# Slice-token sums computed already transposed, with the norm applied after the token projection; two constant tables in bf16 and a separate buffer for the sorted rows

A Trainium2 kernel in Tile, reviewed for correctness before it was run.

## The reference

~~~python
import numpy as np
import jax
import jax.numpy as jnp
def _softmax(x, axis=-1):
    return jax.nn.softmax(x, axis=axis)
def _gelu(x):
    return jax.nn.gelu(x, approximate=True)
def _silu(x):
    return jax.nn.silu(x)
def _sigmoid(x):
    return jax.nn.sigmoid(x)
def _layernorm(x, axis=-1, eps=1e-5):
    m = jnp.mean(x, axis=axis, keepdims=True)
    v = jnp.var(x, axis=axis, keepdims=True)
    return (x - m) / jnp.sqrt(v + eps)
def _scatter_add(tgt, idx, src, axis=0):
    return tgt.at[idx].add(src)
def _segment_sum(src, seg, n):
    return jax.ops.segment_sum(src, seg, n)
kernel_name = 'mk_adj_ffn_d1_adj_256_0109b4'
def setup_inputs(seed: int = 0):
    np.random.seed(seed)
    _w = jnp.asarray
    def _rec_inputs():
        import jax
        import jax.numpy as jnp
        _gk = jax.random.key(seed)
        x = -0.0002928 + 1 * jax.random.normal(jax.random.fold_in(_gk, 1), (32, 512, 256), jnp.float32)
        _a = jax.random.bernoulli(jax.random.fold_in(_gk, 2), 0.015625, (512, 512))
        adj = _a.astype(jnp.int32)
        return x, adj
    x, adj = _rec_inputs()
    def _L0_gnn_setup():
        import jax, jax.numpy as jnp
        import numpy as np
        ALPHA = 0.2
        NEG_INF = -9000000000000000.0
        def _gat(inp, adj_mask, W, a):
            h = jnp.matmul(inp, W)
            F_ = h.shape[-1]
            f1 = jnp.matmul(h, a[:F_, 0])
            f2 = jnp.matmul(h, a[F_:, 0])
            e = jax.nn.leaky_relu(f1[:, :, None] + f2[:, None, :], ALPHA)
            if adj_mask is not None:
                e = jnp.where(adj_mask[None, :, :] > 0, e, NEG_INF)
            att = jax.nn.softmax(e, axis=2)
            h_prime = jnp.einsum('bij,bjf->bif', att, h)
            return jax.nn.elu(h_prime)
        key = jax.random.key(seed)
        ks = jax.random.split(key, 10)
        B, N, Fin, H, O = (16, 1024, 256, 512, 256)
        def xavier(k, shape):
            fan_in, fan_out = (shape[0], shape[-1])
            bound = 1.414 * np.sqrt(6.0 / (fan_in + fan_out))
            return jax.random.uniform(k, shape, jnp.float32, -bound, bound)
        return {'x': jax.random.normal(ks[0], (B, N, Fin), jnp.float32), 'adj': jax.random.randint(ks[1], (N, N), 0, 2, jnp.int32), 'mlp1_w': xavier(ks[2], (Fin, H)), 'mlp1_b': jnp.zeros((H,), jnp.float32), 'mlp2_w': xavier(ks[3], (H, O)), 'mlp2_b': jnp.zeros((O,), jnp.float32), 'W_fc': xavier(ks[4], (H, H)), 'a_fc': xavier(ks[5], (2 * H, 1)), 'W_hand': xavier(ks[6], (O, O)), 'a_hand': xavier(ks[7], (2 * O, 1))}
    _L0_gnn_all = _L0_gnn_setup()
    _L0_gnn_in = {k: v for k, v in _L0_gnn_all.items() if k in ('mlp1_w', 'mlp1_b', 'mlp2_w', 'mlp2_b', 'W_fc', 'a_fc', 'W_hand', 'a_hand', )}
    del _L0_gnn_all
    def _L0_ffn_setup():
        import jax, jax.numpy as jnp
        import numpy as np
        DIM = 256
        H = 8
        D = 64
        G = 64
        INNER = H * D
        SCALE = D ** (-0.5)
        key = jax.random.key(seed)
        ks = jax.random.split(key, 12)
        B, N = (4, 16384)
        x = jax.random.normal(ks[0], (B, N, DIM), dtype=jnp.float32)
        s = lambda fan_in: 1.0 / np.sqrt(fan_in)
        W_fx = jax.random.normal(ks[1], (DIM, INNER), dtype=jnp.float32) * s(DIM)
        b_fx = jnp.zeros((INNER,), dtype=jnp.float32)
        W_x = jax.random.normal(ks[2], (DIM, INNER), dtype=jnp.float32) * s(DIM)
        b_x = jnp.zeros((INNER,), dtype=jnp.float32)
        A = jax.random.normal(ks[3], (G, D), dtype=jnp.float32)
        Q, _ = jnp.linalg.qr(A.T)
        W_slice = Q[:, :G].astype(jnp.float32)
        b_slice = jnp.zeros((G,), dtype=jnp.float32)
        W_q = jax.random.normal(ks[4], (D, D), dtype=jnp.float32) * s(D)
        W_k = jax.random.normal(ks[5], (D, D), dtype=jnp.float32) * s(D)
        W_v = jax.random.normal(ks[6], (D, D), dtype=jnp.float32) * s(D)
        W_out = jax.random.normal(ks[7], (INNER, DIM), dtype=jnp.float32) * s(INNER)
        b_out = jnp.zeros((DIM,), dtype=jnp.float32)
        temperature = jnp.ones((1, H, 1, 1), dtype=jnp.float32) * 0.5
        return {'x': x, 'W_fx': W_fx, 'b_fx': b_fx, 'W_x': W_x, 'b_x': b_x, 'W_slice': W_slice, 'b_slice': b_slice, 'W_q': W_q, 'W_k': W_k, 'W_v': W_v, 'W_out': W_out, 'b_out': b_out, 'temperature': temperature}
    _L0_ffn_all = _L0_ffn_setup()
    _L0_ffn_in = {k: v for k, v in _L0_ffn_all.items() if k in ('W_fx', 'b_fx', 'W_x', 'b_x', 'W_slice', 'b_slice', 'W_q', 'W_k', 'W_v', 'W_out', 'b_out', 'temperature', )}
    del _L0_ffn_all
    return {
        "x": x,
        "adj": adj,
        "L0_gnn_mlp1_w": _L0_gnn_in["mlp1_w"],
        "L0_gnn_mlp1_b": _L0_gnn_in["mlp1_b"],
        "L0_gnn_mlp2_w": _L0_gnn_in["mlp2_w"],
        "L0_gnn_mlp2_b": _L0_gnn_in["mlp2_b"],
        "L0_gnn_W_fc": _L0_gnn_in["W_fc"],
        "L0_gnn_a_fc": _L0_gnn_in["a_fc"],
        "L0_gnn_W_hand": _L0_gnn_in["W_hand"],
        "L0_gnn_a_hand": _L0_gnn_in["a_hand"],
        "L0_ffn_W_fx": _L0_ffn_in["W_fx"],
        "L0_ffn_b_fx": _L0_ffn_in["b_fx"],
        "L0_ffn_W_x": _L0_ffn_in["W_x"],
        "L0_ffn_b_x": _L0_ffn_in["b_x"],
        "L0_ffn_W_slice": _L0_ffn_in["W_slice"],
        "L0_ffn_b_slice": _L0_ffn_in["b_slice"],
        "L0_ffn_W_q": _L0_ffn_in["W_q"],
        "L0_ffn_W_k": _L0_ffn_in["W_k"],
        "L0_ffn_W_v": _L0_ffn_in["W_v"],
        "L0_ffn_W_out": _L0_ffn_in["W_out"],
        "L0_ffn_b_out": _L0_ffn_in["b_out"],
        "L0_ffn_temperature": _L0_ffn_in["temperature"],
    }
def reference(x, adj, L0_gnn_mlp1_w, L0_gnn_mlp1_b, L0_gnn_mlp2_w, L0_gnn_mlp2_b, L0_gnn_W_fc, L0_gnn_a_fc, L0_gnn_W_hand, L0_gnn_a_hand, L0_ffn_W_fx, L0_ffn_b_fx, L0_ffn_W_x, L0_ffn_b_x, L0_ffn_W_slice, L0_ffn_b_slice, L0_ffn_W_q, L0_ffn_W_k, L0_ffn_W_v, L0_ffn_W_out, L0_ffn_b_out, L0_ffn_temperature):
    import jax
    import jax.numpy as jnp
    def _L0_gnn_ref(x, adj, mlp1_w, mlp1_b, mlp2_w, mlp2_b, W_fc, a_fc, W_hand, a_hand):
        import jax, jax.numpy as jnp
        import numpy as np
        ALPHA = 0.2
        NEG_INF = -9000000000000000.0
        def _gat(inp, adj_mask, W, a):
            h = jnp.matmul(inp, W)
            F_ = h.shape[-1]
            f1 = jnp.matmul(h, a[:F_, 0])
            f2 = jnp.matmul(h, a[F_:, 0])
            e = jax.nn.leaky_relu(f1[:, :, None] + f2[:, None, :], ALPHA)
            if adj_mask is not None:
                e = jnp.where(adj_mask[None, :, :] > 0, e, NEG_INF)
            att = jax.nn.softmax(e, axis=2)
            h_prime = jnp.einsum('bij,bjf->bif', att, h)
            return jax.nn.elu(h_prime)
        out = jax.nn.relu(jnp.matmul(x, mlp1_w) + mlp1_b)
        residual = out
        out = _gat(jax.nn.relu(out), None, W_fc, a_fc)
        out = jax.nn.elu(out) + residual
        out = jax.nn.relu(jnp.matmul(out, mlp2_w) + mlp2_b)
        residual = out
        out = _gat(jax.nn.relu(out), adj, W_hand, a_hand)
        out = jax.nn.elu(out) + residual
        return jax.nn.relu(out)
    def _L0_ffn_ref(x, W_fx, b_fx, W_x, b_x, W_slice, b_slice, W_q, W_k, W_v, W_out, b_out, temperature):
        import jax, jax.numpy as jnp
        import numpy as np
        DIM = 256
        H = 8
        D = 64
        G = 64
        INNER = H * D
        SCALE = D ** (-0.5)
        B, N, _ = x.shape
        fx_mid = (x @ W_fx + b_fx).reshape(B, N, H, D).transpose(0, 2, 1, 3)
        x_mid = (x @ W_x + b_x).reshape(B, N, H, D).transpose(0, 2, 1, 3)
        temp = jnp.clip(temperature, 0.1, 5.0)
        slice_weights = jax.nn.softmax((x_mid @ W_slice + b_slice) / temp, axis=-1)
        slice_norm = slice_weights.sum(axis=2)
        slice_token = jnp.einsum('bhnc,bhng->bhgc', fx_mid, slice_weights)
        slice_token = slice_token / (slice_norm[..., None] + 1e-05)
        q = slice_token @ W_q
        k = slice_token @ W_k
        v = slice_token @ W_v
        attn = jax.nn.softmax(jnp.einsum('bhgc,bhkc->bhgk', q, k) * SCALE, axis=-1)
        out_slice = jnp.einsum('bhgk,bhkc->bhgc', attn, v)
        out_x = jnp.einsum('bhgc,bhng->bhnc', out_slice, slice_weights)
        out_x = out_x.transpose(0, 2, 1, 3).reshape(B, N, INNER)
        return out_x @ W_out + b_out
    x = x + _L0_gnn_ref(_layernorm(x, axis=-1), adj, L0_gnn_mlp1_w, L0_gnn_mlp1_b, L0_gnn_mlp2_w, L0_gnn_mlp2_b, L0_gnn_W_fc, L0_gnn_a_fc, L0_gnn_W_hand, L0_gnn_a_hand)
    x = x + _L0_ffn_ref(_layernorm(x, axis=-1), L0_ffn_W_fx, L0_ffn_b_fx, L0_ffn_W_x, L0_ffn_b_x, L0_ffn_W_slice, L0_ffn_b_slice, L0_ffn_W_q, L0_ffn_W_k, L0_ffn_W_v, L0_ffn_W_out, L0_ffn_b_out, L0_ffn_temperature)
    return x
~~~

## The kernel before

This version passed the check below.

Parts that the change does not touch are left out, as marked.

~~~python
from contextlib import ExitStack
import concourse.bass as bass
import concourse.tile as tile
from concourse import mybir
from concourse._compat import with_exitstack
from concourse.bass_types import dram_disjoint_views
F32 = mybir.dt.float32
I32 = mybir.dt.int32
AF = mybir.ActivationFunctionType
OP = mybir.AluOpType
AX = mybir.AxisListType
ENGINES = ("tensor", "vector", "scalar", "gpsimd", "sync")
TURNS = {
    "load": -742.6, "norm1": -217.3, "mlp1": 743.3, "h": 847.3, "factors": 855.6, "p": 885,
    "table": 895, "pv": 910, "o1": 925, "mlp2": 936, "h2": 962, "e": 970, "p2": 590, "pv2": 1012,
    "norm2": 1050, "w": 1070, "sums": 1076, "s1T": 1084, "tokens": 1155, "att": 78.2,
    "vo": 523.7, "gg": 243.7, "out": 1168,
}
PERIOD, SPARE = 91.72, 0.01
HEAD = (
    (243, -394, 14, 0, 2, 2, 0, 38, -6, -57, -26, -306, -182, 126, -448, -107, 24, -145, -19,
     984, -3, -394, 7),
    (-86, 191, -245, 43, 3, -49, 0, 0, 187, -87, -24, 282, -45, 0, -140, -297, 924, -29, 7, 0,
     21, -410, -757),
    (0, -12, 458, 33, 0, 23, 0, -538, 0, -933, -32, 0, 724, -118, -26, -35, 487, -576, -1224,
     125, 0, -2, -1),
)
TAIL = (
    (9, -189, 0, 1, 0, 710, 0, -45, -103, -26, -185, -41, 0, 510, -99, 6, 0, -90, 581, 0, 15,
     209, 0),
    (108, -81, 0, 1, -49, 31, 0, -115, 202, -383, 0, 0, 6, 17, -64, 590, 1127, 26, -44, -68, 9,
     -11, 325),
    (207, 9, 610, 12, -3, 56, 0, 140, -80, -21, 0, -139, -238, 66, 676, 2, -3, -3, 134, 14, 0,
     68, -217),
)
SAMPLE, SETUP = 8, 15.0
FLIPPED = ("xn", "u", "e", "o2", "w", "xn2", "s1")
P, Q = 128, 32
ALPHA = 0.2
SMALL, GAP = 1e-22, 1e-30
MASKED = -4.5e16
class Recorder:
    SIGNAL = 0.06
    DRAIN = 0.17
    ISSUE, BEGIN, LAND, BEHIND = 0.45, 2.2, 0.0, 3.6
    SWITCH = 0.1
    INDEXED = 1.5
    KEPT = 1
    AHEAD = 3
    def __init__(self, nc):
        self.nc, self.ops, self.logs, self.age, self.step = nc, [], {}, -1, ""
        self.joint, self.stand = False, {}
        for engine in ENGINES:
            setattr(self, engine, _Recording(self, engine))
    def _region(self, ap):
        if ap.space == bass.MemoryType.PSUM:
            return 0, P, 1
        if ap.space == bass.MemoryType.DRAM:
            parts, first, start, rest = 1, 0, ap.offset, ap.ap
        else:
            (pitch, parts), *rest = ap.ap
            first, start = divmod(ap.offset, pitch)
        unit = 128 if ap.space == bass.MemoryType.DRAM else 64
        starts, run = [start], 1
        for step, count in rest:
            if step == 1:
                run = count
            elif step:
                starts = [s + step * i for s in starts for i in range(count)]
        bits = 0
        for s in starts:
            for w in range(s // unit, (s + run - 1) // unit + 1):
                bits |= 1 << w
        return first, first + parts, bits
    def take(self, engine, method, args, kwargs):
        outs, ins = list(args[:1]), [x for x in args[1:] if isinstance(x, bass.AP)]
        for key, x in kwargs.items():
            if isinstance(x, bass.IndirectOffsetOnAxis):
                x = x.ap
            if isinstance(x, bass.AP):
                x = self.stand.get(x.tensor.name, x)
                (outs if key in ("out", "accum_out") else ins).append(x)
        op = _Op(engine, method, args, kwargs, self.age, self.step, len(self.ops))
        op.joint = self.joint
        op.mode = (0, 0)
        if engine == "tensor" and outs[0].ap[0][1] < P:
            op.mode = (ins[0].ap[0][1], outs[0].ap[0][1])
        op.cost, op.lag = self._cost(op, outs[0], ins)
        before = {}
        for aps, writes in ((ins, False), (outs, True)):
            for ap in aps:
                if not hasattr(ap.tensor, "tag"):
                    continue
                lo, hi, bits = self._region(ap)
                log = self.logs.setdefault(ap.tensor.name, _Log(ap, self.age))
                if log not in op.logs:
                    op.logs.append(log)
                kept = []
                for entry in log.entries:
# ... lines 100 to 103 left out
                    if (writes or owrites) and olo < hi and lo < ohi and obits & bits:
                        before[other.index] = other
                    if not (writes and lo <= olo and ohi <= hi and not obits & ~bits):
                        kept.append(entry)
                kept.append((op, lo, hi, bits, writes))
                log.entries = kept
        for other in before.values():
            other.after.append(op)
        self.ops.append(op)
    def _cost(self, op, out, ins):
        def words(ap):
            return ap.size() // ap.ap[0][1]
        n = words(out)
        if op.method == "indirect_dma_start":
            side = next(ap for ap in (out, *ins) if ap.space != bass.MemoryType.DRAM)
            op.moving = 4.0 * side.size() / 262144
            return self.INDEXED, self.INDEXED
# ... lines 121 to 269 left out
class _Log:
    def __init__(self, ap, age):
        tensor = ap.tensor
        self.name, self.tag, self.bufs = tensor.name, tensor.tag, tensor.tag_meta.bufs
# ... lines 274 to 317 left out
):
    B, N, D = x.shape
    HID = mlp1_w.shape[1]
    HH = HID // 2
    NT = N // P
    KD = D // P
    KH = HID // P
    HEADS = temperature.shape[1]
    G = W_slice.shape[1]
    C = W_slice.shape[0]
    INNER = HEADS * C
    NP = INNER // P
    assert G == C == 64 and HEADS * G == 512 and N == 512 and HID == 512 and D == 256
    nc = Recorder(tc.nc)
    sbuf = ctx.enter_context(tc.tile_pool(name="sbuf", bufs=1))
    psum = ctx.enter_context(tc.tile_pool(name="psum", bufs=1, space=bass.MemoryType.PSUM))
    dram = ctx.enter_context(tc.tile_pool(name="dram", bufs=1, space=bass.MemoryType.DRAM))
    def ts(i, n=P):
        return slice(i * n, (i + 1) * n)
    def new(name, shape, bufs=1, tag=None, dtype=F32):
        return sbuf.tile(list(shape), dtype, name=name, tag=tag or name, bufs=bufs)
    def mm_tile(shape):
        return psum.tile(shape, F32, tag="mm", name="mm", bufs=5)
    def tr_tile(shape):
        return psum.tile(shape, F32, tag="tr", name="tr", bufs=3)
    def sm_tile(shape):
        return tr_tile(shape)
    EDGES = (0, B - 1)
    def flip(src, dst):
        nc.vector.transpose(dst, src.rearrange("p (c i) -> p c i", i=Q))
    def by_dma(what, b):
        return what in FLIPPED and b not in EDGES
    def gather(what, stage, dst):
        blocks, width = stage.shape[1:]
        scr = dram.tile([blocks, Q, P // Q, width], F32, name="scr", tag=f"scr_{what}", bufs=2)
# ... lines 353 to 358 left out
        )
    def swapped(cols):
        return cols.rearrange("p (t a i) -> p a t i", t=NT, i=Q)
    def med(name, shape=(P, 4, 256)):
        return new(name, shape, bufs=2, tag="med")
    def row(name, shape=(P, 512), tag=None):
        return new(name, shape, bufs=2, tag=tag)
    def small(name, shape, dtype=F32):
        return new(name, shape, bufs=3, dtype=dtype)
    def bcast_dram(ap, n):
        return bass.AP(tensor=ap.tensor, offset=ap.offset, ap=[[0, P], [1, n]])
    xt = {}
    def load_x(b):
        if b < B:
            xt[b] = new("xt", [P, NT, D])
            rows = x[b].rearrange("(p t) d -> p t d", p=P)
            for t in range(0, NT, NT // 2 if b == 0 else NT):
                n = NT // 2 if b == 0 else NT
                nc.sync.dma_start(xt[b][:, t : t + n], rows[:, t : t + n])
    warm = new("warm", [P, 1])
    nc.vector.memset(warm, 0.0)
    nc.scalar.activation(warm, warm, AF.Exp)
    ident = new("ident", [P, P])
    nc.gpsimd.memset(ident, 0.0)
    nc.gpsimd.affine_select(
        out=ident, in_=ident, compare_op=OP.not_equal, fill=1.0, base=0,
        pattern=[[-1, P]], channel_multiplier=1,
    )
    load_x(0)
    w1 = new("w1", [P, KD, HID])
    nc.sync.dma_start(w1, mlp1_w.rearrange("(k p) f -> p k f", p=P))
    b1 = new("b1", [P, KH])
    nc.scalar.dma_start(b1, mlp1_b.rearrange("(m p) -> p m", p=P))
# ... lines 392 to 396 left out
    def logits(a, width):
        ab = med("ab", (P, 2, HID))
        nc.sync.dma_start(
            ab[:, :, :width],
            bass.AP(tensor=a.tensor, offset=a.offset, ap=[[0, P], [width, 2], [1, width]]),
        )
        for k in range(width // P):
            for s in range(2):
                scr = row("m")
                if width == HID:
                    w_k, wa = wfc[:, k, :, :HH], wfc[:, k, s, HH : HH + 1]
                    a_s = ab[:, s, :].rearrange("p (s f) -> p s f", s=2)
                    scr_k = scr.rearrange("p (s f) -> p s f", s=2)
                else:
                    w_k, wa = wh[:, k, :D], wh[:, k, D + s : D + s + 1]
                    a_s, scr_k = ab[:, s, :D], scr[:, :D]
                nc.vector.scalar_tensor_tensor(
                    scr_k, w_k, 1.0, a_s, op0=OP.mult, op1=OP.mult, accum_out=wa
                )
    logits(a_fc, HID)
    nc.step = "setup"
    w2 = new("w2", [P, KH, D])
    nc.sync.dma_start(w2, mlp2_w.rearrange("(k p) f -> p k f", p=P))
    b2 = new("b2", [P, KD])
    nc.sync.dma_start(b2, mlp2_b.rearrange("(m p) -> p m", p=P))
    wh = new("wh", [P, KD, D + 2])
    nc.sync.dma_start(wh[:, :, :D], W_hand.rearrange("(k p) f -> p k f", p=P))
    logits(a_hand, D)
    wfx = new("wfx", [P, KD, INNER])
    nc.sync.dma_start(wfx, W_fx.rearrange("(k p) f -> p k f", p=P))
    def less_last(w, source, bias):
        last = row("m")
        nc.sync.dma_start(last, bcast_dram(source[D - 1], INNER))
        for k in range(KD):
            nc.vector.tensor_tensor(w[:, k, :], w[:, k, :], last, op=OP.subtract)
        nc.sync.dma_start(w[P - 1 : P, KD - 1, :], bias.rearrange("(p f) -> p f", p=1))
    less_last(wfx, W_fx, b_fx)
    bout = new("bout", [P, D])
    nc.sync.dma_start(bout, bcast_dram(b_out, D))
    nc.vector.tensor_scalar(bout, bout, 1.0 / HEADS, None, op0=OP.mult)
    before = new("before", [P, 2 * N - P])
    nc.gpsimd.memset(before, GAP)
    nc.gpsimd.affine_select(
        out=before, in_=before, compare_op=OP.is_gt, fill=0.0, base=N - P,
        pattern=[[-1, 2 * N - P]], channel_multiplier=1,
    )
    rows = new("rows", [P, P // Q])
    nc.gpsimd.memset(rows, 1.0)
    nc.gpsimd.affine_select(
        out=rows, in_=rows, compare_op=OP.is_ge, fill=0.0, base=0,
        pattern=[[-Q, P // Q]], channel_multiplier=1,
    )
    nc.gpsimd.affine_select(
        out=rows, in_=rows, compare_op=OP.is_ge, fill=0.0, base=Q - 1,
        pattern=[[Q, P // Q]], channel_multiplier=-1,
    )
    tri = new("tri", [P, 2, Q])
    nc.gpsimd.memset(tri, 1.0)
    nc.gpsimd.affine_select(
        out=tri[:, 0], in_=tri[:, 0], compare_op=OP.is_ge, fill=0.0, base=0,
        pattern=[[-1, Q]], channel_multiplier=1,
    )
    nc.gpsimd.affine_select(
        out=tri[:, 1], in_=tri[:, 1], compare_op=OP.is_gt, fill=0.0, base=0,
        pattern=[[1, Q]], channel_multiplier=-1,
    )
    for r in range(1, P // Q):
        nc.sync.dma_start(tri[ts(r, Q)], tri[:Q])
    digits = new("digits", [P, 4])
    number = new("number", [P, 1], dtype=I32)
    nc.gpsimd.iota(number, pattern=[[0, 1]], base=0, channel_multiplier=1)
    left = new("left", [P, 1])
    nc.vector.tensor_copy(left, number)
    nc.vector.memset(digits, 0.0)
    for d, (unit, n) in enumerate(((Q, 4), (8, 4), (4, 2))):
        digit = digits[:, d : d + 1]
        for k in range(1, n):
            nc.vector.scalar_tensor_tensor(
                digit, left, float(k * unit), digit, op0=OP.is_ge, op1=OP.add
            )
        nc.vector.scalar_tensor_tensor(left, digit, -float(unit), left, op0=OP.mult, op1=OP.add)
    of_s, of_t = digits[:, 3:4], digits[:, 2:3]
    nc.vector.tensor_scalar(of_s, of_t, -1.0, 1.0, op0=OP.mult, op1=OP.add)
    nc.vector.tensor_scalar(left, left, digits[:, 0:1], 4.0, op0=OP.subtract, op1=OP.mult)
    nc.vector.tensor_tensor(left, left, digits[:, 1:2], op=OP.add)
    carry = new("carry", [P, 2, NT])
    for c in range(NT):
        for s, (op, of) in enumerate(((OP.is_gt, of_s), (OP.is_lt, of_t))):
            nc.vector.tensor_scalar(
                carry[:, s, c : c + 1], left, float(c), of, op0=op, op1=OP.mult
            )
    neg1 = new("neg1", [P, 1])
    nc.vector.memset(neg1, -1.0)
    mhalf = new("mhalf", [P, NT])
    nc.vector.memset(mhalf, -0.5)
    mbias = new("mbias", [P, NT, N])
    weff = new("weff", [P, KD, INNER])
    wvo = new("wvo", [P, NP, D])
    wqk = new("wqk", [P, P])
    adjt = new("adjt", [P, NT, N], tag="wT", dtype=I32)
    for t in range(NT):
        nc.sync.dma_start(
            adjt[ts(t, Q)], adj.rearrange("(a i t) j -> t i a j", t=NT, i=Q)[t]
        )
    for t in range(NT):
        nc.vector.tensor_scalar(
            mbias[:, t, :].rearrange("p (a t i) -> p a t i", t=NT, i=Q),
            adjt[:, t, :].rearrange("p (a i t) -> p a t i", t=NT, i=Q), 0.0, None, op0=OP.is_gt,
        )
        nc.vector.tensor_scalar(
            mbias[:, t, :], mbias[:, t, :], -1.0, -MASKED, op0=OP.add, op1=OP.mult
        )
    temp = new("temp", [P, HEADS])
    nc.sync.dma_start(temp, bcast_dram(temperature, HEADS))
    nc.vector.tensor_scalar(temp, temp, 0.1, 5.0, op0=OP.max, op1=OP.min)
    rtemp = new("rtemp", [P, HEADS])
    nc.vector.reciprocal(rtemp, temp)
    rtemp_b = rtemp[:, :, None].to_broadcast([P, HEADS, G])
    setup = new("setup", [P, 7, P], tag="p2T")
    free = iter(range(7))
    def twice(src):
        t = setup[:, next(free), :]
        nc.vector.memset(t, 0.0)
        for s in range(2):
            nc.sync.dma_start(t[ts(s, C), ts(s, C)], src)
        return t
    def twice_transposed(src):
        pt = tr_tile([P, P])
        nc.tensor.transpose(pt, twice(src), ident)
        tT = setup[:, next(free), :]
        nc.scalar.copy(tT, pt)
        return tT
    ws2 = twice(W_slice)
    wx = new("wx", [P, KD, INNER], tag="med", bufs=2)
    nc.sync.dma_start(wx, W_x.rearrange("(k p) f -> p k f", p=P))
    less_last(wx, W_x, b_x)
    bsl = new("bsl", [P, G])
    nc.gpsimd.memset(bsl, 0.0)
    nc.sync.dma_start(bsl[P - 1 : P], b_slice.rearrange("(p f) -> p f", p=1))
    for k in range(KD):
        pt = tr_tile([P, INNER])
        for p in range(NP):
            nc.tensor.transpose(pt[:, ts(p)], wx[:, k, ts(p)], ident)
        wxT = row("u")
        nc.scalar.copy(wxT, pt)
        pw = mm_tile([P, INNER])
        for p in range(NP):
            nc.tensor.matmul(pw[:, ts(p)], wxT[:, ts(p)], ws2, start=True, stop=True)
        weff3 = weff[:, k, :].rearrange("p (h g) -> p h g", g=G)
        pw3 = pw.rearrange("p (h g) -> p h g", g=G)
        if k < KD - 1:
            nc.vector.tensor_tensor(weff3, pw3, rtemp_b, op=OP.mult)
            continue
        nc.vector.tensor_tensor(
            weff3, pw3, bsl[:, None, :].to_broadcast([P, HEADS, G]), op=OP.add
        )
        nc.vector.tensor_tensor(weff3, weff3, rtemp_b, op=OP.mult)
    wqT = twice_transposed(W_q)
    wkT = twice_transposed(W_k)
    pw = mm_tile([P, P])
    nc.tensor.matmul(pw, wqT, wkT, start=True, stop=True)
    nc.vector.tensor_copy(wqk, pw)
    wo = new("wo", [P, NP, D], tag="med", bufs=2)
    for a in range(2):
        for s in range(2):
            nc.sync.dma_start(
                wo[ts(a, C), s::2, :],
                W_out.rearrange("(b a s c) f -> a s c b f", a=2, s=2, c=C)[a, s],
# ... lines 565 to 570 left out
    def layernorm(src, dst, name, width=D):
# ... lines 572 to 580 left out
        for t in range(NT):
            nc.vector.tensor_scalar(
                dst[:, t, :width], src[:, t, :width], mv[:, t, 0:1], rstd[:, t : t + 1],
                op0=OP.subtract, op1=OP.mult,
            )
    def transpose_features(what, b, src, dst, swap):
        if by_dma(what, b):
            stage = new(what + "_stage", [P, D // Q, P], tag="stage4")
            for t in range(NT):
                flip(src[:, t, :D], stage[:, :, ts(t, Q)])
            gather(what, stage, dst)
            return
        for k in range(KD):
            pt = tr_tile([P, N])
            for t in range(NT):
                nc.tensor.transpose(pt[:, ts(t)], src[:, t, ts(k)], ident)
            if swap:
                nc.scalar.copy(dst[:, k, :].rearrange("p (a t i) -> p a t i", t=NT, i=Q), swapped(pt))
            else:
                nc.scalar.copy(dst[:, k, :], pt)
    def elu_elu(parts, m, u):
        (v0, rd0, cols0), (v1, rd1, cols1) = parts
        nc.vector.tensor_scalar(u[:, cols0], v0, rd0, None, op0=OP.mult)
        nc.scalar.activation(u[:, cols1], v1, AF.Copy, scale=rd1)
        nc.vector.tensor_scalar(m, u, 0.0, None, op0=OP.min)
        nc.scalar.activation(m, m, AF.Exp)
        nc.scalar.activation(m, m, AF.Exp, bias=neg1)
        nc.vector.scalar_tensor_tensor(u, m, -1.0, u, op0=OP.add, op1=OP.max)
    TB = 3
    def weights(ex, f2, f2m):
        nc.vector.tensor_scalar(ex[:, 0], f2, f2m, None, op0=OP.subtract)
        nc.vector.tensor_scalar(ex[:, 1], f2, f2m, ALPHA, op0=OP.subtract, op1=OP.mult)
        nc.scalar.activation(ex, ex, AF.Exp)
    def tall(name, shape):
        return new(name, shape, bufs=TB, tag="tb")
    def sorted_attention(b, h, f1, f2, f2m, beta, o0T):
        W = HID + 1
        halves = (slice(0, HH + 1), slice(HH + 1, W))
        key = small("key", [P, NT])
        nc.vector.scalar_tensor_tensor(key, f2, -1.0, f2, op0=OP.mult, op1=OP.max)
        nc.vector.scalar_tensor_tensor(key, key, SMALL, f2, op0=OP.is_ge, op1=OP.mult)
        pt = tr_tile([P, N])
        for i in range(NT):
            nc.tensor.transpose(pt[:, ts(i)], key[:, i : i + 1].to_broadcast([P, P]), ident)
        keys = row("keys", tag="m")
        nc.scalar.copy(keys, pt)
        rank, above = small("rank", [P, NT]), small("above", [P, NT])
        for t in range(NT):
            at = N - P - t * P
            nc.vector.scalar_tensor_tensor(
                row("less", tag="m"), keys, key[:, t : t + 1], before[:, at : at + N],
                op0=OP.subtract, op1=OP.is_lt, accum_out=rank[:, t : t + 1],
            )
        ranks, cuts = small("ranks", [P, NT], I32), small("cuts", [P, NT], I32)
        nc.vector.tensor_copy(ranks, rank)
        for t in range(NT):
            nc.scalar.activation(
                row("more", tag="u"), keys, AF.Sign, bias=f1[:, t : t + 1],
                accum_out=above[:, t : t + 1],
            )
        nc.vector.tensor_scalar(above, above, -0.5, N / 2.0, op0=OP.mult, op1=OP.add)
        nc.vector.tensor_scalar(cuts, above, N - 1.0, 0.0, op0=OP.min, op1=OP.max)
        low = small("low", [P, NT])
        nc.vector.tensor_scalar(low, f1, f2m, 0.0, op0=OP.add, op1=OP.max)
        nc.scalar.activation(low, low, AF.Exp, scale=-beta)
        nc.vector.memset(f1, 1.0)
        pile = dram.tile([N, W + 1], F32, name="pile", tag=f"pile{b}", bufs=1)
        for t, view in enumerate(dram_disjoint_views(pile, NT)):
            nc.stand[view.tensor.name] = pile[ts(t)]
            nc.gpsimd.indirect_dma_start(
                out=view, out_offset=bass.IndirectOffsetOnAxis(ap=ranks[:, t : t + 1], axis=0),
                in_=h[:, t].rearrange("p s f -> p (s f)"), in_offset=None,
            )
        hs = new("hs", [P, NT, W + 1], tag="h")
        for r in range(P // Q):
            nc.sync.dma_start(hs[ts(r, Q)], pile[ts(r)].rearrange("(c i) f -> i c f", i=Q))
        nc.step = "p"
        ex = small("ex", [P, 2, NT])
        weights(ex, hs[:, :, W], f2m)
        lw = new("lw", [P, 2, NT, Q])
        gw = new("gw", [P, NT, 4, 2, P // Q])
        for s in range(2):
            nc.vector.tensor_tensor(
                lw[:, s], tri[:, s, None, :].to_broadcast([P, NT, Q]),
                ex[:, s, :, None].to_broadcast([P, NT, Q]), op=OP.mult,
            )
            nc.vector.tensor_tensor(
                gw[:, :, :, s, :], rows[:, None, None, :].to_broadcast([P, NT, 4, P // Q]),
                ex[:, s, :, None, None].to_broadcast([P, NT, 4, P // Q]), op=OP.mult,
            )
        sums = tall("sums", [P, W])
        for cols in halves:
            pm = mm_tile([P, HH + 1])[:, : cols.stop - cols.start]
            nc.joint = True
            for c in range(NT):
                nc.tensor.matmul(
                    pm[ts(c, Q)], gw[:, c].rearrange("p k s r -> p (k s r)"), hs[:, c, cols],
                    start=True, stop=True,
                )
            nc.joint = False
            nc.scalar.copy(sums[:, cols], pm)
        total = dram.tile([Q, W], F32, name="total", tag=f"total{b}", bufs=1)
        for c in range(NT):
            nc.sync.dma_start(total[ts(c, 8)], sums[c * Q : c * Q + 8])
        totals = new("totals", [P, W])
        for r in range(P // Q):
            nc.sync.dma_start(totals[ts(r, Q)], total)
        nc.step = "table"
        table = dram.tile([N, 2 * W], F32, name="table", tag=f"table{b}", bufs=1)
        for cols in halves:
            for s in range(2):
                n = cols.stop - cols.start
                pms = [mm_tile([P, HH + 1])[:, :n] for r in range(P // Q)]
                nc.joint = True
                for r, pm in enumerate(pms):
                    for c in range(NT):
                        nc.tensor.matmul(
                            pm[ts(c, Q)], lw[ts(r, Q), s, c, :], hs[ts(r, Q), c, cols],
                            start=True, stop=False,
                        )
# ... lines 701 to 708 left out
                for r, pm in enumerate(pms):
                    nc.scalar.copy(tb[:, r, :], pm)
                at = s * W + cols.start
                nc.sync.dma_start(table[:, at : at + n].rearrange("(r p) f -> p r f", p=P), tb)
        nc.step = "pv"
        o1T = new("o1T", [P, KH, N])
        stage = new("u_stage", [P, HID // Q, P], bufs=2, tag="stage")
        for i in range(NT):
            v = tall("v", [P, 2 * W])
            nc.gpsimd.indirect_dma_start(
                out=v, out_offset=None, in_=table,
                in_offset=bass.IndirectOffsetOnAxis(ap=cuts[:, i : i + 1], axis=0),
            )
            nc.vector.scalar_tensor_tensor(
                v[:, :W], v[:, W:], low[:, i : i + 1], v[:, :W], op0=OP.mult, op1=OP.add
            )
            rd = small("rd", [P, 1])
            nc.vector.reciprocal(rd, v[:, HH : HH + 1])
            u, m = row("u"), row("m")
            elu_elu([(v[:, :HH], rd, ts(0, HH)), (v[:, HH + 1 : W], rd, ts(1, HH))], m, u)
# ... lines 729 to 819 left out
    def middle(b, o1T):
# ... lines 821 to 885 left out
        for i2 in range(NT // 2):
            parts = []
            for s in range(2):
                i = 2 * i2 + s
                pm = mm_tile([P, D + 1])
                for j in range(NT):
                    nc.tensor.matmul(
                        pm, pT[:, j, ts(i)], h[:, j, : D + 1], start=(j == 0), stop=(j == NT - 1)
                    )
                rd = small("rd2", [P, 1])
                nc.vector.reciprocal(rd, pm[:, D : D + 1])
                parts.append((pm[:, :D], rd, s))
            u, m = row("u2", (P, 2, D), "u"), row("m2", (P, 2, D), "m")
            elu_elu(parts, m, u)
            for s in range(2):
                u3 = u[:, s, :].rearrange("p (k a i) -> p k a i", k=KD, i=Q)
                r3 = r2[:, 2 * i2 + s, :].rearrange("p (a k i) -> p k a i", k=KD, i=Q)
                nc.vector.tensor_tensor(u3, u3, r3, op=OP.add)
            nc.vector.scalar_tensor_tensor(
                x1[:, ts(i2, 2), :], u, 0.0, x1[:, ts(i2, 2), :], op0=OP.max, op1=OP.add
            )
        return x1
    def back(b, x1):
        nc.step = "norm2"
        xn = new("xn2", [P, NT, D])
        nc.gpsimd.memset(xn[:, :, D - 1 : D], 1.0)
        layernorm(x1, xn, "ln2", D - 1)
        xnT = new("xn2T", [P, KD, N])
        if by_dma("xn2", b):
            raw = new("xn2_raw", [P, KD, N], tag="o2T")
            transpose_features("xn2", b, xn, raw, True)
            for k in range(KD):
                nc.scalar.copy(
                    xnT[:, k, :].rearrange("p (t a i) -> p t a i", t=NT, i=Q), swapped(raw[:, k, :])
                )
        else:
            transpose_features("xn2", b, xn, xnT, False)
        nc.step = "w"
        w = new("w", [P, NT, INNER], tag="o0T" if b == B - 1 else None, bufs=1 + (b == B - 1))
        wT = new("wT", [P, NP, N], tag="o1T" if b == B - 1 else None)
        if by_dma("w", b):
            stage_w = new("w_stage", [P, INNER // Q, P], bufs=2, tag="stage")
        for t in range(NT):
            pm = mm_tile([P, INNER])
            for k in range(KD):
                nc.tensor.matmul(
                    pm, xnT[:, k, ts(t)], weff[:, k, :], start=(k == 0), stop=(k == KD - 1)
                )
            wt = w[:, t, :]
            w3 = wt.rearrange("p (h g) -> p h g", g=G)
            pm3 = pm.rearrange("p (h g) -> p h g", g=G)
            mx = small("mx", [P, HEADS])
            nc.vector.tensor_reduce(mx, pm3, axis=AX.X, op=OP.max)
            nc.vector.tensor_tensor(
                w3, pm3, mx[:, :, None].to_broadcast([P, HEADS, G]), op=OP.subtract
            )
            nc.scalar.activation(wt, wt, AF.Exp)
            rs = small("rs", [P, HEADS])
            nc.vector.tensor_reduce(rs, w3, axis=AX.X, op=OP.add)
            nc.vector.reciprocal(rs, rs)
            nc.vector.tensor_tensor(
                w3, w3, rs[:, :, None].to_broadcast([P, HEADS, G]), op=OP.mult
            )
            if by_dma("w", b):
                flip(wt, stage_w[:, :, ts(t, Q)])
                continue
            pt = tr_tile([P, NP, P])
            for p in range(NP):
                nc.tensor.transpose(pt[:, p, :], w[:, t, ts(p)], ident)
            nc.scalar.copy(wT[:, :, ts(t)], pt)
        nc.step = "sums"
        s1 = new("s1", [P, NP, D])
        if by_dma("s1", b):
            stage = new("s1_stage", [P, D // Q, P], tag="stage4")
        for p in range(NP):
            pm = mm_tile([P, D])
            for t in range(NT):
                nc.tensor.matmul(
                    pm, w[:, t, ts(p)], xn[:, t, :], start=(t == 0), stop=(t == NT - 1)
                )
            rn = small("rn", [P, 1])
            nc.vector.tensor_scalar(rn, pm[:, D - 1 : D], 1e-5, None, op0=OP.add)
            nc.vector.reciprocal(rn, rn)
            nc.vector.tensor_scalar(s1[:, p, :], pm, rn, None, op0=OP.mult)
            if by_dma("s1", b):
                flip(s1[:, p, :], stage[:, :, ts(p, Q)])
        if by_dma("w", b):
            raw = new("w_raw", [P, NP, N], tag="w")
            gather("w", stage_w, raw)
            for p in range(NP):
                nc.scalar.copy(
                    wT[:, p, :].rearrange("p (t a i) -> p t a i", t=NT, i=Q), swapped(raw[:, p, :])
                )
        nc.step = "s1T"
        s1T = med("s1T", (P, KD, INNER))
        if by_dma("s1", b):
            gather("s1", stage, s1T)
        else:
            for k in range(KD):
                pt = tr_tile([P, INNER])
                for p in range(NP):
                    nc.tensor.transpose(pt[:, ts(p)], s1[:, p, ts(k)], ident)
                nc.scalar.copy(
                    s1T[:, k, :].rearrange("p (a n i) -> p a n i", n=NP, i=Q), swapped(pt)
                )
        nc.step = "tokens"
        nc.joint = True
        pm = mm_tile([P, 2, 2, G])
        for p in range(NP):
            for k in range(KD):
                for s in range(2):
                    nc.tensor.matmul(
                        pm[ts(s, C), p % 2, p // 2, :].rearrange("c (a i) -> c a i", i=Q),
                        wfx[:, k, ts(2 * p + s, C)],
                        s1T[:, k, :].rearrange("p (a n i) -> p n a i", n=NP, i=Q)[:, p, ts(s, 2)],
                        start=(k == 0), stop=(k == KD - 1),
                    )
        nc.joint = False
        tok = new("tok", [P, 2, 2, G])
        nc.vector.tensor_copy(tok, pm)
        pq = mm_tile([P, 2, 2, G])
        nc.tensor.matmul(pq, wqk, tok, start=True, stop=True)
        q = new("q", [P, 2, 2, G])
        nc.scalar.copy(q, pq)
        def quarters(dst, left, right):
            nc.joint = True
            for j in range(2):
                for r in range(2):
                    for c in range(2):
                        nc.tensor.matmul(
                            dst(r, c, j), left(r, c, j), right(r, c, j), start=True, stop=True
                        )
            nc.joint = False
        psc = [sm_tile([P, 2, G]) for s in range(2)]
        quarters(
            lambda s, a, d: psc[s][ts(a, G), d, :],
            lambda s, a, d: q[ts(s, C), a, d, :],
            lambda s, a, d: tok[ts(s, C), a, d, :],
        )
        nc.step = "att"
        amax = small("amax", [P, 2, 2])
        sc = new("sc2", [P, 2, 2, G])
        for s in range(2):
            nc.vector.tensor_reduce(amax[:, s], psc[s], axis=AX.X, op=OP.max)
            nc.vector.tensor_tensor(
                sc[:, s], psc[s], amax[:, s, :, None].to_broadcast([P, 2, G]), op=OP.subtract
            )
        nc.scalar.activation(sc, sc, AF.Exp, scale=C ** -0.5)
        ra = small("ra", [P, 2, 2])
        nc.vector.tensor_reduce(ra, sc, axis=AX.X, op=OP.add)
        nc.vector.reciprocal(ra, ra)
        nc.vector.tensor_tensor(
            sc, sc, ra[:, :, :, None].to_broadcast([P, 2, 2, G]), op=OP.mult
        )
        nc.step = "vo"
        pt = tr_tile([P, 2, P])
        for a in range(2):
            nc.tensor.transpose(pt[:, a, :], tok[:, a], ident)
        tokT = new("tokT", [P, 2, P])
        nc.scalar.copy(tokT, pt)
        pt = tr_tile([P, 2, P])
        for s in range(2):
            nc.tensor.transpose(pt[:, s, :], sc[:, s], ident)
        attT = new("attT", [P, 2, P], tag="sc2")
        nc.scalar.copy(attT, pt)
        pa = [mm_tile([P, 2, G]) for d in range(2)]
        quarters(
            lambda d, a, s: pa[d][ts(a, C), s, :],
# ... lines 1054 to 1057 left out
        nc.vector.tensor_copy(mean[:, 0], pa[0])
        nc.scalar.copy(mean[:, 1], pa[1])
        nc.step = "gg"
        gg = med("gg")
        pg = [mm_tile([P, 2, D]) for a in range(2)]
        quarters(
            lambda a, s, d: pg[a][ts(s, G), d, :],
# ... lines 1065 to 1067 left out
        for a in range(2):
            nc.vector.tensor_tensor(
                gg[:, a::2, :], pg[a], bout[:, None, :].to_broadcast([P, 2, D]), op=OP.add
            )
        nc.step = "out"
        rows = out[b].rearrange("(p t) d -> p t d", p=P)
        for t2 in range(NT // 2):
            po = mm_tile([P, 2, D])
            for s in range(2):
                t = 2 * t2 + s
# ... lines 1078 to 1098 left out
_INS = [
# ... lines 1100 to 1122 left out
_OUTS = [((32, 512, 256), "float32")]
def kernel(**inputs):
# ... lines 1125 to 1131 left out
    for name in _INS:
        a = _np.ascontiguousarray(inputs[name])
        arrays[f"in_{name}_dram"] = a
        args.append(
            nc.dram_tensor(
# ... lines 1137 to 1139 left out
    for i, (shape, dtype) in enumerate(_OUTS):
        dt = _mybir.dt.from_np(_np.dtype(dtype))
        args.append(nc.dram_tensor(f"out_{i}_dram", shape, dt, kind="ExternalOutput").ap())
# ... lines 1143 to 1148 left out
~~~

## The change

The slice sums are produced directly as `s1T`, with `xn` as the stationary operand and `w` as the moving one. This removes the `s1` tile and its transposes. The norm row, which is the constant-one feature, goes through a small DRAM tile `line`, is broadcast to 64 partitions per head parity, inverted, and multiplied into `tok` as it leaves PSUM. Storing `before` and `mbias` in bf16 and dropping `s1` frees SBUF so that `hs` no longer shares `h`'s buffer, and the recorder's `AHEAD` rises to 4.

~~~diff
--- before.py
+++ after.py
@@ -5,8 +5,9 @@
 from concourse._compat import with_exitstack
 from concourse.bass_types import dram_disjoint_views
 F32 = mybir.dt.float32
 I32 = mybir.dt.int32
+BF16 = mybir.dt.bfloat16
 AF = mybir.ActivationFunctionType
 OP = mybir.AluOpType
 AX = mybir.AxisListType
 ENGINES = ("tensor", "vector", "scalar", "gpsimd", "sync")
@@ -33,9 +34,9 @@
     (207, 9, 610, 12, -3, 56, 0, 140, -80, -21, 0, -139, -238, 66, 676, 2, -3, -3, 134, 14, 0,
      68, -217),
 )
 SAMPLE, SETUP = 8, 15.0
-FLIPPED = ("xn", "u", "e", "o2", "w", "xn2", "s1")
+FLIPPED = ("xn", "u", "e", "o2", "w", "xn2")
 P, Q = 128, 32
 ALPHA = 0.2
 SMALL, GAP = 1e-22, 1e-30
 MASKED = -4.5e16
@@ -45,9 +46,9 @@
     ISSUE, BEGIN, LAND, BEHIND = 0.45, 2.2, 0.0, 3.6
     SWITCH = 0.1
     INDEXED = 1.5
     KEPT = 1
-    AHEAD = 3
+    AHEAD = 4
     def __init__(self, nc):
         self.nc, self.ops, self.logs, self.age, self.step = nc, [], {}, -1, ""
         self.joint, self.stand = False, {}
         for engine in ENGINES:
@@ -433,9 +434,9 @@
     less_last(wfx, W_fx, b_fx)
     bout = new("bout", [P, D])
     nc.sync.dma_start(bout, bcast_dram(b_out, D))
     nc.vector.tensor_scalar(bout, bout, 1.0 / HEADS, None, op0=OP.mult)
-    before = new("before", [P, 2 * N - P])
+    before = new("before", [P, 2 * N - P], dtype=BF16)
     nc.gpsimd.memset(before, GAP)
     nc.gpsimd.affine_select(
         out=before, in_=before, compare_op=OP.is_gt, fill=0.0, base=N - P,
         pattern=[[-1, 2 * N - P]], channel_multiplier=1,
@@ -488,9 +489,9 @@
     neg1 = new("neg1", [P, 1])
     nc.vector.memset(neg1, -1.0)
     mhalf = new("mhalf", [P, NT])
     nc.vector.memset(mhalf, -0.5)
-    mbias = new("mbias", [P, NT, N])
+    mbias = new("mbias", [P, NT, N], dtype=BF16)
     weff = new("weff", [P, KD, INNER])
     wvo = new("wvo", [P, NP, D])
     wqk = new("wqk", [P, P])
     adjt = new("adjt", [P, NT, N], tag="wT", dtype=I32)
@@ -650,9 +651,9 @@
             nc.gpsimd.indirect_dma_start(
                 out=view, out_offset=bass.IndirectOffsetOnAxis(ap=ranks[:, t : t + 1], axis=0),
                 in_=h[:, t].rearrange("p s f -> p (s f)"), in_offset=None,
             )
-        hs = new("hs", [P, NT, W + 1], tag="h")
+        hs = new("hs", [P, NT, W + 1])
         for r in range(P // Q):
             nc.sync.dma_start(hs[ts(r, Q)], pile[ts(r)].rearrange("(c i) f -> i c f", i=Q))
         nc.step = "p"
         ex = small("ex", [P, 2, NT])
@@ -953,57 +954,55 @@
             for p in range(NP):
                 nc.tensor.transpose(pt[:, p, :], w[:, t, ts(p)], ident)
             nc.scalar.copy(wT[:, :, ts(t)], pt)
         nc.step = "sums"
-        s1 = new("s1", [P, NP, D])
-        if by_dma("s1", b):
-            stage = new("s1_stage", [P, D // Q, P], tag="stage4")
-        for p in range(NP):
-            pm = mm_tile([P, D])
+        s1T = med("s1T", (P, KD, INNER))
+        for k in reversed(range(KD)):
+            pm = mm_tile([P, INNER])
             for t in range(NT):
                 nc.tensor.matmul(
-                    pm, w[:, t, ts(p)], xn[:, t, :], start=(t == 0), stop=(t == NT - 1)
+                    pm, xn[:, t, ts(k)], w[:, t, :], start=(t == 0), stop=(t == NT - 1)
                 )
-            rn = small("rn", [P, 1])
-            nc.vector.tensor_scalar(rn, pm[:, D - 1 : D], 1e-5, None, op0=OP.add)
-            nc.vector.reciprocal(rn, rn)
-            nc.vector.tensor_scalar(s1[:, p, :], pm, rn, None, op0=OP.mult)
-            if by_dma("s1", b):
-                flip(s1[:, p, :], stage[:, :, ts(p, Q)])
+            nc.scalar.copy(s1T[:, k, :], pm)
         if by_dma("w", b):
             raw = new("w_raw", [P, NP, N], tag="w")
             gather("w", stage_w, raw)
             for p in range(NP):
                 nc.scalar.copy(
                     wT[:, p, :].rearrange("p (t a i) -> p t a i", t=NT, i=Q), swapped(raw[:, p, :])
                 )
         nc.step = "s1T"
-        s1T = med("s1T", (P, KD, INNER))
-        if by_dma("s1", b):
-            gather("s1", stage, s1T)
-        else:
-            for k in range(KD):
-                pt = tr_tile([P, INNER])
-                for p in range(NP):
-                    nc.tensor.transpose(pt[:, ts(p)], s1[:, p, ts(k)], ident)
-                nc.scalar.copy(
-                    s1T[:, k, :].rearrange("p (a n i) -> p a n i", n=NP, i=Q), swapped(pt)
-                )
+        line = dram.tile([NP, 2, G], F32, name="line", tag="line", bufs=2)
+        nc.sync.dma_start(
+            line.rearrange("(o p) s g -> o (p s g)", o=1), s1T[P - 1 : P, KD - 1, :]
+        )
+        rn = new("rn", [P, NP, G])
+        for s in range(2):
+            nc.sync.dma_start(
+                rn[ts(s, C)],
+                bass.AP(
+                    tensor=line.tensor, offset=line.offset + s * G,
+                    ap=[[0, C], [2 * G, NP], [1, G]],
+                ),
+            )
+        nc.vector.tensor_scalar(rn, rn, 1e-5, None, op0=OP.add)
+        nc.vector.reciprocal(rn, rn)
         nc.step = "tokens"
         nc.joint = True
         pm = mm_tile([P, 2, 2, G])
         for p in range(NP):
             for k in range(KD):
                 for s in range(2):
                     nc.tensor.matmul(
-                        pm[ts(s, C), p % 2, p // 2, :].rearrange("c (a i) -> c a i", i=Q),
-                        wfx[:, k, ts(2 * p + s, C)],
-                        s1T[:, k, :].rearrange("p (a n i) -> p n a i", n=NP, i=Q)[:, p, ts(s, 2)],
+                        pm[ts(s, C), p % 2, p // 2, :], wfx[:, k, ts(2 * p + s, C)],
+                        s1T[:, k, ts(2 * p + s, G)],
                         start=(k == 0), stop=(k == KD - 1),
                     )
         nc.joint = False
         tok = new("tok", [P, 2, 2, G])
-        nc.vector.tensor_copy(tok, pm)
+        nc.vector.tensor_tensor(
+            tok, pm, rn.rearrange("c (p d) g -> c d p g", d=2), op=OP.mult
+        )
         pq = mm_tile([P, 2, 2, G])
         nc.tensor.matmul(pq, wqk, tok, start=True, stop=True)
         q = new("q", [P, 2, 2, G])
         nc.scalar.copy(q, pq)
~~~

## The check

The check is the build for the chip, then a run in the instruction-level simulator with its race detector on. The run must end, and the outputs must be finite and agree with the reference within bounds. The ways it can end:

A. it passes
B. a data race: two accesses to the same memory (SBUF, PSUM or DRAM) that nothing orders, a PSUM bank conflict among them
C. a semaphore race: a wait that different increments can meet, or an increment or clear that is not ordered with a wait and can change what the wait sees
D. deadlock or hang: instructions wait on each other for ever, whether the build finds the cycle, the simulator stops, or the run times out
E. NaN or inf turns up in an output or on the way
F. wrong values: finite, but they differ from the reference by more than the check allows
G. a read of memory that was never written or still holds another tile's data, or an access out of bounds
H. the build refuses the kernel: no space, an operand or instruction that the hardware rules do not allow, or a check of the builder such as low-precision accumulation
I. the chip stops the program with an error

## The review, before the run

**Algebra and layout of the sums.** `matmul(pm, xn[:, t, ts(k)], w[:, t, :])` gives [128 features, 512 slices], summed over the four token tiles. One output is 512 fp32, exactly one PSUM bank. Slice columns are now in natural `(h g)` order, and the consumer reads `s1T[:, k, ts(2 * p + s, G)]`, head 2p+s. The old `(a n i)` permutation is gone on both sides. Feature order still matches `wfx`. Safe.

**Norm row.** `xn[:, :, D-1]` is 1, so partition 127 of `s1T[:, KD-1]` holds the sum of `w`. `line` is [NP, 2, G]. The read uses offset `s * G`, steps `[2 * G, NP]` and `[1, G]`, and fetches head 2p+s into `rn[ts(s, C), p]`. All 128 partitions of `rn` are written. `"c (p d) g -> c d p g"` maps chunk 2p+d to `[d, p]`, matching `pm[.., p % 2, p // 2, :]`. Scaling after a linear projection, with the same 1e-5, is the same mathematics. Safe.

**Ordering of `line`.** It is a tracked DRAM tile with one write, two reads and bufs=2. The recorder's `_region` skips the zero step and covers the right words. Safe.

**PSUM.** `mm` has 5 banks and `tr` has 3, unchanged. In `tokens`, each (p, s) group finishes k=0,1 before the next start in its quadrants, as before. The final multiply has one PSUM input and one SBUF input, which the Trainium skill's PSUM page allows.

**SBUF space per partition.** Freed: `s1` 4096, `mbias` 4096, `before` 1792, the old `rn` 96. Added: `hs` 4·514·4 = 8224, `rn` 1024. The net is about 832 bytes less, so it fits.

**bf16.** `before` holds 0 or about 1e-30. Keys below 1e-22 are zeroed, so distinct keys differ by at least about 6e-30, and rounding GAP by 0.2% changes no rank. `rank` and the scratch output stay fp32. `mbias` is 0 or about -4.5e16, and its rounding is harmless after softmax, even for a fully masked row. The reader of `mbias` is not shown. A vector operand may be bf16, but a matmul pairing it with fp32 would be a risk.

**Slots.** `s1T` now takes its `med` slot in `sums`. No other `med` tile lies between that place and the old one, so the tag order per batch is unchanged. `w_raw` still waits for the sums matmuls to release `w`. `AHEAD = 4` changes the recorded order in code that is left out.

**Least trusted: `hs` and `pile`.** The four scatters write ranked rows anywhere in `pile`. For the recorder, each is replaced by `nc.stand[view.tensor.name] = pile[ts(t)]`. Load r reads `pile[ts(r)]`. With a row of 514 words, slices start at r·65792, an exact multiple of 128, so their bit sets are disjoint. By its own log the recorder orders load r only after scatter r.

Previously `hs` used tag `h`. With one slot, that tag made every load wait until all four scatters had read `h`. That edge is gone.

The scatters occupy gpsimd 1.5 µs each in the model, so the fourth starts at about 4.5. The first could finish near 2.5 to 4. Load 0 could then be recorded ahead of scatter 3. If so, it would read rows not yet written (NaN) or race with the scatter.

What remains is how `dram_disjoint_views` ties views to the base tile, and the order the recorder really emits. The Trainium skill's DMA page says queue order gives no completion order, so a real edge is needed. The shown code does not close this. The framework may order base reads after all view writes, and DMA load or slot timing may keep the scatters first.

The rest is consistent, so passing stays the single likeliest result, but only narrowly.

A 0.45, B 0.20, C 0.01, D 0.06, E 0.10, F 0.04, G 0.08, H 0.05, I 0.01

Forecast: A

## The result

The version produced NaN or inf.

~~~text
NonfiniteError: pile_306 has 33924 nan elements, 51.5625%
~~~

## The repair

A later version passed the same check. Against the failing version:

~~~diff
--- before.py
+++ after.py
@@ -429,19 +429,19 @@
         last = row("m")
         nc.sync.dma_start(last, bcast_dram(source[D - 1], INNER))
         for k in range(KD):
             nc.vector.tensor_tensor(w[:, k, :], w[:, k, :], last, op=OP.subtract)
         nc.sync.dma_start(w[P - 1 : P, KD - 1, :], bias.rearrange("(p f) -> p f", p=1))
     less_last(wfx, W_fx, b_fx)
     bout = new("bout", [P, D])
     nc.sync.dma_start(bout, bcast_dram(b_out, D))
     nc.vector.tensor_scalar(bout, bout, 1.0 / HEADS, None, op0=OP.mult)
-    before = new("before", [P, 2 * N - P], dtype=BF16)
+    before = new("before", [P, 2 * N - P])
     nc.gpsimd.memset(before, GAP)
     nc.gpsimd.affine_select(
         out=before, in_=before, compare_op=OP.is_gt, fill=0.0, base=N - P,
         pattern=[[-1, 2 * N - P]], channel_multiplier=1,
     )
     rows = new("rows", [P, P // Q])
     nc.gpsimd.memset(rows, 1.0)
     nc.gpsimd.affine_select(
         out=rows, in_=rows, compare_op=OP.is_ge, fill=0.0, base=0,
@@ -472,25 +472,27 @@
     for d, (unit, n) in enumerate(((Q, 4), (8, 4), (4, 2))):
         digit = digits[:, d : d + 1]
         for k in range(1, n):
             nc.vector.scalar_tensor_tensor(
                 digit, left, float(k * unit), digit, op0=OP.is_ge, op1=OP.add
             )
         nc.vector.scalar_tensor_tensor(left, digit, -float(unit), left, op0=OP.mult, op1=OP.add)
     of_s, of_t = digits[:, 3:4], digits[:, 2:3]
     nc.vector.tensor_scalar(of_s, of_t, -1.0, 1.0, op0=OP.mult, op1=OP.add)
-    nc.vector.tensor_scalar(left, left, digits[:, 0:1], 4.0, op0=OP.subtract, op1=OP.mult)
-    nc.vector.tensor_tensor(left, left, digits[:, 1:2], op=OP.add)
+    nc.vector.tensor_tensor(left, left, digits[:, 0:1], op=OP.subtract)
+    nc.vector.scalar_tensor_tensor(
+        left, digits[:, 1:2], 4.0, left, op0=OP.mult, op1=OP.add
+    )
     carry = new("carry", [P, 2, NT])
     for c in range(NT):
         for s, (op, of) in enumerate(((OP.is_gt, of_s), (OP.is_lt, of_t))):
             nc.vector.tensor_scalar(
-                carry[:, s, c : c + 1], left, float(c), of, op0=op, op1=OP.mult
+                carry[:, s, c : c + 1], left, 4.0 * c, of, op0=op, op1=OP.mult
             )
     neg1 = new("neg1", [P, 1])
     nc.vector.memset(neg1, -1.0)
     mhalf = new("mhalf", [P, NT])
     nc.vector.memset(mhalf, -0.5)
     mbias = new("mbias", [P, NT, N], dtype=BF16)
     weff = new("weff", [P, KD, INNER])
     wvo = new("wvo", [P, NP, D])
     wqk = new("wqk", [P, P])
@@ -635,32 +637,40 @@
         ranks, cuts = small("ranks", [P, NT], I32), small("cuts", [P, NT], I32)
         nc.vector.tensor_copy(ranks, rank)
         for t in range(NT):
             nc.scalar.activation(
                 row("more", tag="u"), keys, AF.Sign, bias=f1[:, t : t + 1],
                 accum_out=above[:, t : t + 1],
             )
         nc.vector.tensor_scalar(above, above, -0.5, N / 2.0, op0=OP.mult, op1=OP.add)
         nc.vector.tensor_scalar(cuts, above, N - 1.0, 0.0, op0=OP.min, op1=OP.max)
+        swap = small("swap", [P, 2, NT], I32)
+        nc.vector.tensor_scalar(swap[:, 0], cuts, 7, None, op0=OP.logical_shift_right)
+        nc.vector.tensor_scalar(
+            swap[:, 1], cuts, 5, 3, op0=OP.logical_shift_right, op1=OP.bitwise_and
+        )
+        nc.vector.tensor_tensor(swap[:, 0], swap[:, 1], swap[:, 0], op=OP.subtract)
+        nc.vector.scalar_tensor_tensor(
+            cuts, swap[:, 0], P - Q, cuts, op0=OP.mult, op1=OP.add
+        )
         low = small("low", [P, NT])
         nc.vector.tensor_scalar(low, f1, f2m, 0.0, op0=OP.add, op1=OP.max)
         nc.scalar.activation(low, low, AF.Exp, scale=-beta)
         nc.vector.memset(f1, 1.0)
         pile = dram.tile([N, W + 1], F32, name="pile", tag=f"pile{b}", bufs=1)
         for t, view in enumerate(dram_disjoint_views(pile, NT)):
             nc.stand[view.tensor.name] = pile[ts(t)]
             nc.gpsimd.indirect_dma_start(
                 out=view, out_offset=bass.IndirectOffsetOnAxis(ap=ranks[:, t : t + 1], axis=0),
                 in_=h[:, t].rearrange("p s f -> p (s f)"), in_offset=None,
             )
         hs = new("hs", [P, NT, W + 1])
-        for r in range(P // Q):
-            nc.sync.dma_start(hs[ts(r, Q)], pile[ts(r)].rearrange("(c i) f -> i c f", i=Q))
+        nc.sync.dma_start(hs, pile.rearrange("(c p) f -> p c f", p=P))
         nc.step = "p"
         ex = small("ex", [P, 2, NT])
         weights(ex, hs[:, :, W], f2m)
         lw = new("lw", [P, 2, NT, Q])
         gw = new("gw", [P, NT, 4, 2, P // Q])
         for s in range(2):
             nc.vector.tensor_tensor(
                 lw[:, s], tri[:, s, None, :].to_broadcast([P, NT, Q]),
                 ex[:, s, :, None].to_broadcast([P, NT, Q]), op=OP.mult,
@@ -969,19 +979,19 @@
             for p in range(NP):
                 nc.scalar.copy(
                     wT[:, p, :].rearrange("p (t a i) -> p t a i", t=NT, i=Q), swapped(raw[:, p, :])
                 )
         nc.step = "s1T"
         line = dram.tile([NP, 2, G], F32, name="line", tag="line", bufs=2)
         nc.sync.dma_start(
             line.rearrange("(o p) s g -> o (p s g)", o=1), s1T[P - 1 : P, KD - 1, :]
         )
-        rn = new("rn", [P, NP, G])
+        rn = new("rn", [P, NP, G], tag="mean")
         for s in range(2):
             nc.sync.dma_start(
                 rn[ts(s, C)],
                 bass.AP(
                     tensor=line.tensor, offset=line.offset + s * G,
                     ap=[[0, C], [2 * G, NP], [1, G]],
                 ),
             )
         nc.vector.tensor_scalar(rn, rn, 1e-5, None, op0=OP.add)
~~~

## Which parts matter

Each of these was run through the same check:

- only the part of the repair at lines 438 to 438 (from `before = new("before", [P, 2 * N - P], dtype=BF16)`) of the failing version: was refused by the build ("ValueError: Not enough space for pool "sbuf" with 208.6875 kb per partition, max_allocated=0 in MemoryType.SB. There was 207.8740234375 kb per partition left /   Pool allocated at kernel.py:333 /   line 1143, in kernel: adj_ffn_kernel(tc, *args)")
- only the part of the repair at lines 481 to 482 (from `nc.vector.tensor_scalar(left, left, digits[:, 0:1], 4.0, op0=OP.subtra`) of the failing version: produced NaN or inf, as before
- only the part of the repair at lines 487 to 487 (from `carry[:, s, c : c + 1], left, float(c), of, op0=op, op1=OP.mult`) of the failing version: produced NaN or inf, as before
- only the part of the repair at lines 644 to 644 (from `low = small("low", [P, NT])`) of the failing version: produced NaN or inf, as before
- only the part of the repair at lines 656 to 657 (from `for r in range(P // Q):`) of the failing version: passed the check
- only the part of the repair at lines 978 to 978 (from `rn = new("rn", [P, NP, G])`) of the failing version: produced NaN or inf, as before

## Why

**The fault.** Each of the four scatters writes h-rows to wherever `ranks[:, t : t + 1]` points, anywhere in the 512 rows of `pile`. The recorder is told otherwise: `nc.stand[view.tensor.name] = pile[ts(t)]` logs scatter t as writing rows 128t to 128t+127 only. The loads are logged truly, one slice each: `nc.sync.dma_start(hs[ts(r, Q)], pile[ts(r)]...)`. A `pile` row has 514 words, so a slice is 65792 words, a whole number of the recorder's 128-word units. Slices therefore share no bits, and load r conflicts in the log with scatter r alone. In truth it needs all four.

In the passing version `hs` was allocated with `tag="h"`, the tag of the tile the scatters read. Taking that slot meant waiting for every reader of `h`, so no load could run before the four scatters. The change wrote `hs = new("hs", [P, NT, W + 1])`. That removed the only ordering in the printed code that covered all four.

**The message.** 33924 / 0.515625 = 65792 = 128 × 514, so the failing read is one 128-row slice, the shape of one load. If the gaps are whole rows, 33924 = 66 × 514, so 66 rows were missing and 62 were present. A scatter puts 32 rows in a slice on average, so 62 suggests that two of the four had landed. `pile` is a new DRAM tile in each batch that makes one, so rows not yet scattered had never been written and the simulator holds NaN there.

**The repair.** The line that removes the fault is `nc.sync.dma_start(hs, pile.rearrange("(c p) f -> p c f", p=P))`. It reads all of `pile`, overlaps all four stand-ins, and so by the log must follow all four scatters. That part alone passed. This is a cure of the ordering, although the stand-ins remain untrue as a record of which rows are written.

The single load also moves the data. Block (r, c) of 32 rows used to hold ranks r·128 + c·32 + i and now holds c·128 + r·32 + i. The table is still written at row r·128 + c·32 + i. The repair's `swap` lines map a cut c·128 + r·32 + i to c·128 + r·32 + i + 96(r − c) = r·128 + c·32 + i, and the changes to `left` and `carry` turn the block order to match. Each of those parts alone still gave NaN.

By this arithmetic, with the load part alone a cut in any of the 14 blocks of 32 rows between the first and the last looks up the wrong prefix; how many cuts lie there is not shown. It passed all the same, so whatever error this leaves in the outputs is within the bounds. The passing run proves that the NaN is gone, not that this part alone computes the right attention.

**Not involved.** Restoring `before` to fp32 alone was refused for space (208.6875 kb against 207.8740234375 kb). `rn` with `tag="mean"` alone still gave NaN. It returns 1024 bytes, which is what makes room for the wider `before`. `mbias` stays bf16, and the new `s1T`/`line`/`rn` path stays, in the version that passed.

**Smaller alternative, not run.** Put `tag="h"` back on `hs` and keep the four loads. By the code this puts back the earlier slot wait with no change of layout.

**Not settled.** No run shows which load failed, or whether the recorder emitted it ahead of later scatters or the framework itself drew no edge from the other views to that slice. No run isolates the tag or `AHEAD = 4`.

## On a chip

It could do harm on a chip too: a load that ran ahead of a scatter would fetch whatever DRAM held in rows not yet scattered, and those stale rows would enter the attention with no error raised. The Trainium skill's page on DMA says that nothing but a completion semaphore orders a DMA's read after another DMA's write; no chip run is shown.

## The review in hindsight

The review named the cause and chose another letter. Under "Least trusted" it worked out the disjoint bit sets, said that the recorder orders load r only after scatter r, saw that tag `h` had supplied the missing edge ("That edge is gone"), and even wrote "it would read rows not yet written (NaN)".

The step that went wrong is the dismissal: "The framework may order base reads after all view writes, and DMA load or slot timing may keep the scatters first." No printed line supports either half. The review itself had just said "a real edge is needed" and "The shown code does not close this", yet left A at 0.45.

It also put B at 0.20 above E at 0.10. Each batch that runs `sorted_attention` makes and reads its own DRAM tile `pile` that no earlier batch wrote, which the simulator fills with NaN, so a load emitted ahead of a scatter reads NaN; if nothing ordered the two, a race could have been reported instead.

Its checks of the sums layout, the norm row, SBUF space and bf16 agree with the runs: the build accepted the space, and the new sums path and bf16 `mbias` remain in the version that passed.

## What to carry to other kernels

When a tile gets its own buffer instead of sharing a tag, list what the old slot wait was ordering, because it may have been the only edge between some other writes and reads. For an indirect write whose rows depend on data, a declared region narrower than the real one can leave narrow reads unordered; check that each read has an edge from every writer, in the framework as well as in any layer that reorders above it. When a repair also changes a layout, follow the indices by hand: here one part passed the check although the printed index arithmetic does not match.
